# A change to a kernel

A Trainium2 kernel in raw Bass. Each change is traced through the code before it is run; then its result is given, and at the end why.

## The inputs

From the reference program:

~~~python
kernel_name = 'mk_flamingo_gated_d1_seqx_r4_fe80a8'
~~~

The reference program's inputs, by name, type and shape:

~~~text
x: float32 [32, 112, 256]
ctx_1024: float32 [32, 375, 256]
mask_BxS2_bk0: bool [32, 375]
g_xattn: float32 [1]
g_ffn: float32 [1]
L0_xattn_kv_gate: float32 []
L0_xattn_gamma_media: float32 [256]
L0_xattn_beta_media: float32 [256]
L0_xattn_gamma_lat: float32 [256]
L0_xattn_beta_lat: float32 [256]
L0_xattn_Wq: float32 [256, 512]
L0_xattn_Wk: float32 [256, 512]
L0_xattn_Wv: float32 [256, 512]
L0_xattn_Wout: float32 [512, 256]
L0_ffn_conf_w: float32 [8, 256]
L0_ffn_conf_b: float32 [8]
L0_ffn_gate_w: float32 [8, 1024, 256]
L0_ffn_up_w: float32 [8, 1024, 256]
L0_ffn_down_w: float32 [8, 256, 1024]
L0_ffn_wealth: float32 [8]
~~~

## The kernel

This version passes the check below. Parts that the changes do not touch are left out, as marked.

~~~python
from contextlib import ExitStack
import concourse.bass as bass
from concourse import mybir
F32 = mybir.dt.float32
F32R = mybir.dt.float32r
F16 = mybir.dt.float16
I32 = mybir.dt.int32
U8 = mybir.dt.uint8
ALU = mybir.AluOpType
ACT = mybir.ActivationFunctionType
AX = mybir.AxisListType
P = 128
B, S, D = 32, 112, 256
SC = 375
CJ, CP = 3, 125
KD = D // P
H, DH = 8, 64
INNER = H * DH
# ... lines 19 to 24 left out
E, I = 8, 1024
# ... lines 26 to 33 left out
SLOTS = 3
# ... lines 35 to 37 left out
TOK = B * S
PAIRS = B // 2
CAP = TOK + P
NT = (2 * TOK + E * (P - 1)) // P
XROWS = E * CAP + P
XW = D + 2
WCOL = 3 * KD * I
# ... lines 45 to 51 stand in the diff
    ctx = ExitStack()
    with ctx:
        def sem(name):
            return ctx.enter_context(nc.semaphore(name))
# ... lines 56 to 61 left out
        gates = sb("gates", [P, 2], F32)
        minus_half = sb("minus_half", [P, 4], F32)
        counts = sb("counts", [S, E], F32)
        turn = sb("turn", [1, 64], F32)
        before = sb("before", [1, E, E], F32)
# ... lines 67 to 71 left out
        pad_row_f = sb("pad_row_f", [1, E], F32)
        pad_row_i = sb("pad_row_i", [1, E], I32)
# ... lines 74 to 80 left out
        reg_off = sb("reg_off", [1, E], F32)
        padrows = sb("padrows", [P, XW], F32)
# ... lines 83 to 98 left out
        confb = sb("confb", [S, 2, E], F32, pa)
# ... lines 100 to 107 left out
        regoff_b = sb("regoff_b", [S, E], F32, pa)
        first_pref = sb("first_pref", [S, E], F32, pa)
        tok_id = sb("tok_id", [S, 2], F32, pa)
# ... lines 111 to 136 left out
        ex = sb("ex", [S, 2, E], F32, pa)
        bids = sb("bids", [S, 2, E], F32, pa)
        tmp = sb("tmp", [S, 2, E], F32, pa)
        top = sb("top", [S, 2, 2], F32, pa)
        pick = sb("pick", [S, 2], F32, pa)
        oh = sb("oh", [S, 2, 2, E], F32, pa)
        both = sb("both", [S, 2, E], F32, pa)
        gap = sb("gap", [S, 2], F32, pa)
        gexp = sb("gexp", [S, 2], F32, pa)
        w1 = sb("w1", [S, 2], F32, pa)
        wt = sb("wt", [S, 2, 2], F32, pa)
        slot = sb("slot", [S, 2, E], F32, pa)
        slot_c = sb("slot_c", [S, 2, 2], F32, pa)
# ... lines 150 to 162 left out
        rank_P = ptP[1][0:S, 0, S:P]
        tot_P = ptP[1][0:S, 1, S:S + E]
# ... lines 165 to 167 left out
        W2 = sb("W2", [P, SLOTS, 2, WCOL], F32R, pb)
# ... lines 169 to 182 left out
        s_carry = sem("s_carry")
        s_wld, s_cld, s_const, s_ident, s_pad0 = sem("s_wld"), sem("s_cld"), sem("s_const"), sem("s_ident"), sem("s_pad0")
        s_abs, s_reach, s_vsum, s_vch = sem("s_abs"), sem("s_reach"), sem("s_vsum"), sem("s_vch")
        s_wsplit, s_wready, s_gate, s_dconst = sem("s_wsplit"), sem("s_wready"), sem("s_gate"), sem("s_dconst")
        s_xc = [sem(f"s_xc{i}") for i in range(2)]
        s_mask = [sem(f"s_mask{i}") for i in range(2)]
        s_xres = [sem(f"s_xres{i}") for i in range(2)]
        s_x1st = [sem(f"s_x1st{i}") for i in range(2)]
        s_bn, s_mv, s_rch, s_rstd, s_z = sem("s_bn"), sem("s_mv"), sem("s_rch"), sem("s_rstd"), sem("s_z")
        s_piece, s_phi, s_plo = sem("s_piece"), sem("s_phi"), sem("s_plo")
        s_zhi, s_zsplit, s_madd = sem("s_zhi"), sem("s_zsplit"), sem("s_madd")
        s_sim, s_max, s_exp, s_pt = sem("s_sim"), sem("s_max"), sem("s_exp"), sem("s_pt")
        s_pthi, s_ptlo, s_pv = sem("s_pthi"), sem("s_ptlo"), sem("s_pv")
        s_rinv, s_ao, s_aot, s_aohi, s_aolo, s_y, s_x1 = [sem(n) for n in (
            "s_rinv", "s_ao", "s_aot", "s_aohi", "s_aolo", "s_y", "s_x1")]
        s_bn1, s_mv1, s_rch1, s_rs1, s_z2, s_z2t, s_z2c, s_logit, s_lg = [sem(n) for n in (
            "s_bn1", "s_mv1", "s_rch1", "s_rs1", "s_z2", "s_z2t", "s_z2c", "s_logit", "s_lg")]
# ... lines 200 to 206 stand in the diff
        s_at, s_athi, s_atlo, s_down, s_yw, s_add = [sem(n) for n in (
            "s_at", "s_athi", "s_atlo", "s_down", "s_yw", "s_add")]
        def need(eng, semaphore, count):
            if not isinstance(count, int) or count > 0:
                eng.wait_ge(semaphore, count)
        def apart(eng):
            eng.sem_inc(s_carry, 1)
        def holds(b, lo, hi):
            return lo <= b <= hi if isinstance(b, int) else True
        def seq(b, n):
            if isinstance(b, int) and b > B - 3 and n >= PK:
                n -= KD
# ... lines 219 to 224 stand in the diff
            def load_rows(b, p):
                need(sp, s_z, b - 1)
                apart(sp)
                bb = bass.ds(b, 1)
                sp.dma_start(xc[p][:, :, :], ctxt[bb, :, :].rearrange("a (p j) d -> (a p) j d", j=CJ)).then_inc(s_xc[p], 16)
                sp.dma_start(xl[p][:, :], x[bb, :, :].rearrange("a s d -> (a s) d")).then_inc(s_xc[p], 16)
            def load_mask(b, p):
                need(sp, s_madd, b - 1)
                apart(sp)
                sp.dma_start(mraw[p][:, :], mask[bass.ds(b, 1), :].to_broadcast([S, SC])).then_inc(s_mask[p], 16)
            def load_residual(b, p):
                need(sp, s_x1, b - 1)
                apart(sp)
                sp.dma_start(xres[p][:, :], x[bass.ds(b, 1), :, :].rearrange("a s d -> (a s) d")).then_inc(s_xres[p], 16)
            def store_x1(b, p):
                sp.wait_ge(s_x1, b + 1)
                apart(sp)
                sp.dma_start(out[bass.ds(b * S, S), :], x1[p][:, :]).then_inc(s_x1st[p], 16)
            def stage_weights(e, q):
                sp.wait_ge(s_wready, 1)
                need(sp, s_wlo, e * WPB + q)
                apart(sp)
                sp.dma_start(wstage, wffn[bass.ds(e, 1), :, q * WCH:(q + 1) * WCH].rearrange("a p c -> (a p) c")).then_inc(s_wst, 16)
            def put_weights(e, q):
                sp.wait_ge(s_wlo, e * WPB + q + 1)
                apart(sp)
                sp.dma_start(wsp[bass.ds(e, 1), :, :, q * WCH:(q + 1) * WCH].rearrange("a p h c -> (a p) h c"),
                             wparts[:, :, :].bitcast(F32)).then_inc(s_wput, 16)
            def turn_of(b, g, k):
                p = k % 2
                if holds(b, 0, B - 1):
                    load_rows(b, p)
                if holds(b, 1, B):
# ... lines 258 to 298 stand in the diff
            nc.gpsimd.memset(ones[:, :], 1.0).then_inc(s_ident, 1)
            nc.gpsimd.memset(minus_half[:, :], -0.5)
            for i in range(2):
# ... lines 302 to 307 left out
            nc.gpsimd.memset(counts[:, :], 0.0)
            nc.gpsimd.memset(padrows[:, :], 0.0).then_inc(s_ident, 1)
# ... lines 310 to 318 left out
            pool.dma_start(xs[E * CAP:E * CAP + P, :], padrows[:, :]).then_inc(s_pad0, 16)
            pool.dma_start(out[TOK:TOK + P, :], padrows[:, 0:D]).then_inc(s_pad0, 16)
            def rstd(b):
                chain = [0]
                def link(ins):
                    chain[0] += 1
                    ins.then_inc(s_rch, 1)
                    pool.wait_ge(s_rch, b * 5 + chain[0])
                    apart(pool)
# ... lines 328 to 336 left out
                nc.gpsimd.tensor_tensor(lat, lat, rs_t[:, 2:3], ALU.mult).then_inc(s_rstd, 1)
            def rows_lo(b, p):
                pool.wait_ge(s_zhi, b + 1)
                apart(pool)
                nc.gpsimd.tensor_tensor(zTs[p][:, 1, :, :], zT[:, :, :], zTs[p][:, 0, :, :].bitcast(F32), ALU.subtract).then_inc(s_zsplit, 1)
            def mask_bias(b, p):
# ... lines 343 to 345 left out
                nc.gpsimd.tensor_scalar(madd[p][:, 0:SC].rearrange("q (j r) -> q j r", j=CJ),
                                        mraw[p][:, :].rearrange("q (r j) -> q j r", j=CJ),
                                        NEG, None, ALU.mult).then_inc(s_madd, 1)
            def rstd1(b):
                pool.wait_ge(s_mv1, b + 1)
                apart(pool)
                nc.gpsimd.tensor_scalar(rs1[:, 0:1], mv1[:, 1:2], EPS, None, ALU.add).then_inc(s_rch1, 1)
# ... lines 353 to 355 left out
            def split_weights(b):
                pool.wait_ge(s_wst, 16 * (b + 1) if isinstance(b, int) else b * 16 + 16)
                need(pool, s_wput, b * 16)
                apart(pool)
                nc.gpsimd.tensor_copy(wparts[:, 0, :], wstage).then_inc(s_whi, 1)
                pool.wait_ge(s_whi, b + 1)
                apart(pool)
                nc.gpsimd.tensor_tensor(wparts[:, 1, :], wstage, wparts[:, 0, :].bitcast(F32), ALU.subtract).then_inc(s_wlo, 1)
            def copy_rows(b, p, pair):
                pool.wait_ge(s_z2, b + 1)
                need(pool, s_scat, pair * 64)
# ... lines 367 to 369 left out
            def scatter(pair):
# ... lines 371 to 373 left out
                for p in range(2):
                    for c in range(2):
                        pool.indirect_dma_start(xs[:, :], bass.IndirectOffsetOnAxis(ap=slot_i[:, c, p:p + 1], axis=0),
                                                zrow[:, p, c, :], None).then_inc(s_scat, 16)
            def load_count(b, p, step):
# ... lines 379 to 384 stand in the diff
                    rows_lo(b + 2, p)
                if holds(b, 0, B - 4):
# ... lines 387 to 398 stand in the diff
            rstd(1)
            rows_lo(1, 1)
            rstd(2)
            body(0, 0)
            body(1, 1)
            with pool.Fori(1, PAIRS - 2) as j:
# ... lines 405 to 408 left out
            def load_tile(t, k):
                row = pool.value_load(t_row_i[0:1, t:t + 1] if isinstance(t, int) else t_row_i[0:1, bass.ds(t, 1)],
                                      min_val=0, max_val=E * CAP)
                pool.dma_start(xt[k][:, :], xs[bass.ds(row, P), :]).then_inc(s_xt[k], 16)
            def add_tile(t, k):
                pool.wait_ge(s_yw, t + 1)
                apart(pool)
                pool.indirect_dma_start(out[:, :], bass.IndirectOffsetOnAxis(ap=xt[k][:, D:D + 1].bitcast(I32), axis=0),
                                        ysb[k % 2][:, :], None, compute_op=ALU.add).then_inc(s_add, 16)
            def step(t, k):
# ... lines 419 to 421 left out
                if holds(t, 0, NT - 3):
                    load_tile(t + 2, (k + 2) % 4)
                if holds(t, 1, NT):
                    add_tile(t - 1, (k - 1) % 4)
            pool.wait_ge(s_tab, 1)
# ... lines 427 to 436 stand in the diff
                for k in range(4):
                    step(j * 4 + (3 + k), (3 + k) % 4)
            for t in range(59, NT + 1):
# ... lines 440 to 442 left out
        def _(act):
# ... lines 444 to 449 left out
            act.dma_start(confb[:, :, :].rearrange("p a e -> p (a e)"), confbw[0:1, :].to_broadcast([S, 2 * E])).then_inc(s_cld, 16)
            act.wait_ge(s_cld, 64)
            nc.scalar.activation(gates[:, :], scal_sb[:, 0:2], ACT.Tanh).then_inc(s_gate, 1)
# ... lines 453 to 457 left out
            def rows_out(b):
                need(act, s_zsplit, b)
# ... lines 460 to 466 left out
            def piece_hi(b, p, n):
# ... lines 468 to 471 left out
                elif n < PV_:
# ... lines 473 to 476 left out
            def exps(b, p, h):
                n = b * H + h
                act.wait_ge(s_max, n + 1)
                need(act, s_pt, n - 1)
                nc.scalar.activation(pr[h % 2][:, :], ms[h % 2][:, :], ACT.Exp, bias=nmax[p][:, h:h + 1], scale=-1.0,
                                     accum_out=rsum[p][:, h:h + 1]).then_inc(s_exp, 1)
            def probs_hi(b, h):
                n = b * H + h
                act.wait_ge(s_pt, n + 1)
                need(act, s_pv, n - 1)
                nc.scalar.activation(pT[h % 2][:, 0, :, 0:S], ptP[h % 2][0:KR, :, 0:S], ACT.Copy, scale=P_TOP).then_inc(s_pthi, 1)
# ... lines 488 to 493 left out
            def route_exps(pair):
                act.wait_ge(s_lg, pair * 2 + 2)
                nc.scalar.activation(ex[:, :, :], lg[:, :, :], ACT.Exp, scale=-1.0).then_inc(s_rexp, 1)
            def route_gap(pair):
                act.wait_ge(s_oh, pair + 1)
# ... lines 499 to 509 stand in the diff
                            rows_out(b + 2)
                        if h == 2:
                            rows_hi(b + 2, p)
# ... lines 513 to 527 stand in the diff
            for n in range(NPIECE):
                if n == PZ:
                    rows_out(1)
                    rows_hi(1, 1)
                elif n != PZ + 1:
# ... lines 533 to 535 left out
            with act.Fori(1, PAIRS - 2) as j:
# ... lines 537 to 543 left out
            def silu(t, i):
                act.wait_ge(s_gu, t * 2 + (i + 1))
                need(act, s_act, (t - 1) * 2 + (i + 1))
                nc.scalar.activation(sg[i][:, :], gP[i][:, :], ACT.Silu).then_inc(s_silu, 1)
            def act_hi(t, q, i):
                act.wait_ge(s_at, t * 2 + (i + 1))
                need(act, s_down, t)
                nc.scalar.activation(aT[q][i][:, 0, :, :], aP[i][:, :, :], ACT.Copy).then_inc(s_athi, 1)
            def weigh(t, k):
                act.wait_ge(s_down, t + 2)
                need(act, s_add, (t - 1) * 16)
                nc.scalar.activation(ysb[k % 2][:, :], yP[:, :], ACT.Copy, scale=xt[k][:, D + 1:D + 2]).then_inc(s_yw, 1)
            def step(t, k):
# ... lines 557 to 563 left out
                if holds(t, 0, NT - 1):
                    silu(t, 1)
                if holds(t, 0, NT - 1):
# ... lines 567 to 572 stand in the diff
            for t in range(3):
                step(t, t % 4)
            with act.Fori(0, 14) as j:
# ... lines 576 to 580 left out
        def _(dve):
# ... lines 582 to 584 left out
            nc.vector.tensor_scalar(reg_off[:, :], iot[0:1, 0:E], float(CAP), None, ALU.mult)
            nc.vector.tensor_copy(tok_id[:, 0:1], iot[0:S, 0:1])
            nc.vector.tensor_scalar(tok_id[:, 1:2], iot[0:S, 0:1], float(S), None, ALU.add)
            nc.vector.tensor_scalar(padrows[:, D:D + 1].bitcast(I32), iot[:, 0:1], float(TOK), None, ALU.add).then_inc(s_dconst, 1)
            for e in range(E):
                nc.vector.memset(regoff_b[:, e:e + 1], float(e * CAP))
                nc.vector.memset(first_pref[:, e:e + 1], float(E - e))
            dve.wait_ge(s_cld, 64)
            nc.vector.tensor_scalar(lnkv[:, :, :], lnv[:, 2:4, :], scal_sb[:, 2:3], None, ALU.mult).then_inc(s_reach, 1)
# ... lines 594 to 598 left out
            for i in (0, 1, 3):
                nc.vector.tensor_tensor(ws[:, 1, i, :], wr[:, i, :], ws[:, 0, i, :].bitcast(F32), ALU.subtract)
            dve.wait_ge(s_abs, 1)
            def vlink(n, ins):
                ins.then_inc(s_vch, 1)
# ... lines 604 to 624 left out
            nc.vector.tensor_scalar(gates[:, 0:1], gates[:, 0:1], vmax[:, :], None, ALU.mult).then_inc(s_wready, 1)
# ... lines 626 to 641 left out
            def norm_rows(b, p):
# ... lines 643 to 646 left out
                nc.vector.tensor_scalar(z[0:S, 3, :], xl[p][:, :], mv[0:S, 3, 0:1], rs[0:S, 3:4], ALU.subtract, ALU.mult).then_inc(s_z, 1)
            def latents_out(b):
                need(dve, s_zsplit, b)
                for k in range(KD):
# ... lines 651 to 653 left out
                    nc.vector.tensor_scalar(zT[:, k, QC:QC + S], src, lnv[:, 2, k:k + 1], lnv[:, 3, k:k + 1], ALU.mult, ALU.add).then_inc(s_plo, 1)
            def piece_lo(b, p, n):
# ... lines 656 to 664 left out
                nc.vector.tensor_tensor(o, i, hi, ALU.subtract).then_inc(s_plo, 1)
            def masked_max(b, p, h):
# ... lines 667 to 672 left out
                nc.vector.tensor_tensor_reduce(out=ms[h % 2][:, :], in0=simP[h % 2][0:S, 0:NK], in1=madd[p][:, :], scale=-SCALE,
                                               scalar=3.0e38, op0=ALU.add, op1=ALU.min, accum_out=nmax[p][:, h:h + 1]).then_inc(s_max, 1)
            def probs_lo(b, h):
                n = b * H + h
                dve.wait_ge(s_pthi, n + 1)
                nc.vector.scalar_tensor_tensor(out=pT[h % 2][:, 1, :, 0:S], in0=ptP[h % 2][0:KR, :, 0:S], scalar=P_TOP,
                                               in1=pT[h % 2][:, 0, :, 0:S], op0=ALU.mult, op1=ALU.subtract).then_inc(s_ptlo, 1)
            def heads_out(b, p):
                dve.wait_ge(s_pv, b * H + H)
                nc.vector.reciprocal(rinv[:, :], rsum[p][:, :]).then_inc(s_rinv, 1)
                dve.wait_ge(s_rinv, b + 1)
                need(dve, s_aot, b)
                nc.vector.tensor_tensor(ao[:, :].rearrange("p (h d) -> p h d", h=H), oP[0:S, :].rearrange("p (h d) -> p h d", h=H),
                                        rinv[:, :].unsqueeze(2).to_broadcast([S, H, DH]), ALU.mult).then_inc(s_ao, 1)
            def heads_out_lo(b):
                dve.wait_ge(s_aohi, b + 1)
                nc.vector.tensor_tensor(aoT[:, 1, :, :], aoT_P, aoT[:, 0, :, :].bitcast(F32), ALU.subtract).then_inc(s_aolo, 1)
            def residual(b, p):
                dve.wait_ge(s_y, b + 1)
                dve.wait_ge(s_xres[p], load_count(b, p, 16))
                need(dve, s_x1st[p], load_count(b, p, 16) - 16)
                nc.vector.scalar_tensor_tensor(out=x1[p][:, :], in0=y_P, scalar=gates[0:S, 0:1], in1=xres[p][:, :],
                                               op0=ALU.mult, op1=ALU.add).then_inc(s_x1, 1)
                dve.wait_ge(s_x1, b + 1)
                nc.vector.bn_stats(bn1[:, :], x1[p][:, :]).then_inc(s_bn1, 1)
                dve.wait_ge(s_bn1, b + 1)
                need(dve, s_rs1, b)
                apart(dve)
                nc.vector.bn_aggr(mv1[:, :], bn1[:, :]).then_inc(s_mv1, 1)
            def norm2(b, p):
                dve.wait_ge(s_rs1, b + 1)
                need(dve, s_zcopy, b - 1)
                nc.vector.tensor_scalar(z2[p][:, :], x1[p][:, :], mv1[:, 0:1], rs1[:, 1:2], ALU.subtract, ALU.mult).then_inc(s_z2, 1)
            def per_expert(ap):
                return ap.unsqueeze(1).to_broadcast([S, 2, E])
# ... lines 708 to 799 stand in the diff
                need(dve, s_rexp, pair)
                nc.vector.tensor_tensor(lg[:, p, :], lg_P, confb[:, 0, :], ALU.add).then_inc(s_lg, 1)
            norm_stats(0, 0)
# ... lines 803 to 806 left out
            for n in range(NPIECE):
                if n == PZ:
                    latents_out(1)
                elif n != PZ + 1:
# ... lines 811 to 814 left out
            body(1, 1)
            with dve.Fori(1, PAIRS - 2) as j:
                body(j * 2, 0, j)
# ... lines 818 to 828 stand in the diff
            tlink(nc.vector.tensor_copy(nt_f[:, :], nt_i[:, :]))
# ... lines 830 to 837 stand in the diff
            tlink(nc.vector.tensor_scalar(t_exp_i[:, :], t_exp[:, :], float(E - 1), None, ALU.min))
            tlink(nc.vector.tensor_scalar(jump[:, :], nt_f[:, :], -float(P), float(CAP), ALU.mult, ALU.add))
            tlink(nc.vector.tensor_tensor(past_jump[:, :, :], past[:, :, :], jump[:, :].unsqueeze(1).to_broadcast([1, 64, E]), ALU.mult))
            tlink(nc.vector.tensor_reduce(t_row[:, :], past_jump[:, :, :], AX.X, ALU.add))
            tlink(nc.vector.scalar_tensor_tensor(out=t_row[:, :], in0=turn[:, :], scalar=float(P), in1=t_row[:, :], op0=ALU.mult, op1=ALU.add))
            nc.vector.tensor_scalar(t_row_i[:, :], t_row[:, :], float(E * CAP), None, ALU.min).then_inc(s_tab, 1)
            def tile_lo(t, q):
                dve.wait_ge(s_xthi, t + 1)
                nc.vector.tensor_tensor(xT[q][:, 1, :, :], xP[:, :, :], xT[q][:, 0, :, :].bitcast(F32), ALU.subtract).then_inc(s_xtlo, 1)
            def gated(t, i):
                dve.wait_ge(s_silu, t * 2 + (i + 1))
                need(dve, s_at, (t - 1) * 2 + (i + 1))
                nc.vector.tensor_tensor(act_h[i][:, :], uP[i][:, :], sg[i][:, :], ALU.mult).then_inc(s_act, 1)
            def act_lo(t, q, i):
                dve.wait_ge(s_athi, t * 2 + (i + 1))
                nc.vector.tensor_tensor(aT[q][i][:, 1, :, :], aP[i][:, :, :], aT[q][i][:, 0, :, :].bitcast(F32), ALU.subtract).then_inc(s_atlo, 1)
# ... lines 854 to 865 left out
            dve.wait_ge(s_scat, 64 * PAIRS)
# ... lines 867 to 875 left out
        def _(pe):
# ... lines 877 to 920 left out
            def probs_T(b, h):
                n = b * H + h
                pe.wait_ge(s_exp, n + 1)
                need(pe, s_ptlo, n - 1)
                for c in range(KC):
                    last = nc.tensor.transpose(ptP[h % 2][0:KR, c, 0:S], pr[h % 2][:, c * KR:(c + 1) * KR], ident[0:S, 0:S])
                last.then_inc(s_pt, 1)
            def values(b, p, h):
                n = b * H + h
                pe.wait_ge(s_ptlo, n + 1)
                if h == 0:
                    pe.wait_ge(s_plo, seq(b - 1, NPIECE))
                    need(pe, s_ao, b)
                product(oP[:, h * DH:(h + 1) * DH], lambda k, a: pT[h % 2][:, a, k, :],
                        lambda k, a: v[p][:, a, k, h * DH:(h + 1) * DH], KC).then_inc(s_pv, 1)
# ... lines 936 to 945 left out
            def norm2_T(b, p):
                pe.wait_ge(s_z2, b + 1)
                for k in range(KD):
                    last = nc.tensor.transpose(z2T_P[:, k, :], z2[p][:, k * P:(k + 1) * P], ident[0:S, 0:S])
                last.then_inc(s_z2t, 1)
            def confidences(b):
                pe.wait_ge(s_z2c, b + 1)
                need(pe, s_lg, b)
                for k in range(KD):
                    last = nc.tensor.matmul(lg_P, z2T[:, k, :], confT[:, k, :], start=k == 0, stop=k == KD - 1)
                last.then_inc(s_logit, 1)
            def ranks(b, pair):
                pe.wait_ge(s_oh, pair + 1)
                pe.wait_ge(s_ptlo, b * H + 2 if holds(b, 0, B - 1) else B * H)
                nc.tensor.matmul(rank_P[:, 0:E], earlier[:, :], both[:, 0, :], start=True, stop=True)
                nc.tensor.matmul(rank_P[:, E:2 * E], earlier[:, :], both[:, 1, :], start=True, stop=False)
                nc.tensor.matmul(rank_P[:, E:2 * E], ones[0:S, 0:S], both[:, 0, :], start=False, stop=True)
                nc.tensor.matmul(tot_P, ones[0:S, 0:S], both[:, 0, :], start=True, stop=False)
                nc.tensor.matmul(tot_P, ones[0:S, 0:S], both[:, 1, :], start=False, stop=True).then_inc(s_rank, 1)
            def body(b, p, pair=None):
                for h in range(H):
# ... lines 967 to 995 stand in the diff
                last = nc.tensor.matmul(fP[0][:, 0:INNER], ones[:, :], absw[:, k * INNER:(k + 1) * INNER], start=k == 0, stop=k == KD - 1)
            last.then_inc(s_vsum, 1)
            pe.wait_ge(s_wready, 1)
            rows_T(0)
            for n in range(NPIECE):
                if n == PZ:
                    rows_T(1)
                elif n != PZ + 1:
# ... lines 1004 to 1006 left out
            with pe.Fori(1, PAIRS - 2) as j:
# ... lines 1008 to 1011 left out
            def tile_T(t, k):
                pe.wait_ge(s_xt[k], t // 4 * 16 + 16 if isinstance(t, int) else (t - k) * 4 + 16)
                need(pe, s_xtlo, t)
# ... lines 1015 to 1017 left out
            def weights_of(slot_, a, off, n):
                return W2[:, bass.ds(slot_, 1), a, off:off + n].rearrange("p s c -> p (s c)")
            def gate_up(t, q, i, slot_):
                if i == 0:
                    pe.wait_ge(s_xtlo, t + 1)
                need(pe, s_act, (t - 1) * 2 + (i + 1))
# ... lines 1024 to 1027 left out
            def act_T(t, i):
                pe.wait_ge(s_act, t * 2 + (i + 1))
                need(pe, s_atlo, (t - 1) * 2 + (i + 1))
# ... lines 1031 to 1033 left out
            def down(t, q, slot_):
                pe.wait_ge(s_atlo, t * 2 + 2)
                need(pe, s_yw, t)
                product(yP[:, :], lambda k, a: aT[q][k // 4][:, a, k % 4, :],
                        lambda k, a: weights_of(slot_, a, WD + k * D, D), IB).then_inc(s_down, 1)
            def expert_of(t):
                ap = t_exp_i[0:1, t:t + 1] if isinstance(t, int) else t_exp_i[0:1, bass.ds(t, 1)]
                return pe.value_load(ap, min_val=0, max_val=E - 1)
# ... lines 1042 to 1048 stand in the diff
                if holds(t, 0, NT - 2):
                    tile_T(t + 1, (k + 1) % 4)
                if holds(t, 0, NT - 1):
                    gate_up(t, q, 1, slot_)
# ... lines 1053 to 1056 left out
            def steps(last_slot, turns):
                for t, k in turns:
                    e = slot_ = None
                    if holds(t, 0, NT - 1):
                        e = expert_of(t)
                        slot_ = e % SLOTS
                    step(t, k, e, slot_, last_slot)
                    last_slot = slot_
            pe.wait_ge(s_tab, 1)
# ... lines 1066 to 1068 left out
            with pe.Fori(0, 14) as j:
                steps(expert_of(j * 4 + 2) % SLOTS, [(j * 4 + (3 + k), (3 + k) % 4) for k in range(4)])
            steps(expert_of(58) % SLOTS, [(t, t % 4) for t in range(59, NT + 1)])
# ... lines 1072 to 1100 left out
~~~

## The check

Each version is built for the chip and then run in the instruction-level simulator with its race detector on. The run must end, and the outputs must be finite and agree with the reference within bounds. A version can fail by a data race, a semaphore race, a deadlock, NaN or inf, wrong values, a read of memory that it has not written, or a refusal by the build. The simulator fills memory that was never written with NaN and refuses most reads of bytes that still belong to an earlier tile.

## Change 1, to the kernel above

~~~diff
--- before.py
+++ after.py
@@ -45,7 +45,9 @@
 WG, WU, WD = 0, KD * I, 2 * KD * I
 WPB = B // E
 WCH = WCOL // WPB
+WLD = 6
 RCHAIN = 26
+CHOOSE_AT = {2: (2, 2, 1), 3: (2, 2, 1), 4: (2, 1, 1)}
 def build(nc, x, ctxt, mask, scal, lnw, wqkv, wout, confw, confbw, wffn, out):
     xs = nc.dram_tensor("routed_rows", (XROWS, XW), F32).ap()
     wsp = nc.dram_tensor("split_experts", (E, P, 2, WCOL), F32).ap()
@@ -200,7 +202,7 @@
         s_rexp, s_route, s_oh, s_gexp, s_rank, s_slots, s_zcopy, s_scat = [sem(n) for n in (
             "s_rexp", "s_route", "s_oh", "s_gexp", "s_rank", "s_slots", "s_zcopy", "s_scat")]
         s_wst, s_whi, s_wlo, s_wput = sem("s_wst"), sem("s_whi"), sem("s_wlo"), sem("s_wput")
-        s_tab, s_tabch, s_padw, s_wld2 = sem("s_tab"), sem("s_tabch"), sem("s_padw"), sem("s_wld2")
+        s_padr, s_tab, s_tabch, s_padw, s_wld2 = [sem(n) for n in ("s_padr", "s_tab", "s_tabch", "s_padw", "s_wld2")]
         s_xt = [sem(f"s_xt{i}") for i in range(4)]
         s_xtp, s_xthi, s_xtlo, s_gu, s_silu, s_act = [sem(n) for n in (
             "s_xtp", "s_xthi", "s_xtlo", "s_gu", "s_silu", "s_act")]
@@ -219,6 +221,10 @@
             return b * NPIECE + (PRO + n)
         def zseq(b, k):
             return k if isinstance(b, int) and b == 0 else seq(b - 2, PZ + k)
+        def put_pads(eng, experts):
+            for e in experts:
+                r = eng.value_load(pad_row_i[0:1, e:e + 1], min_val=0, max_val=E * CAP - P)
+                eng.dma_start(xs[bass.ds(r, P), :], padrows[:, :]).then_inc(s_padw, 16)
         block = ctx.enter_context(nc.Block())
         @block.sync
         def _(sp):
@@ -258,41 +264,45 @@
                     load_mask(b - 1, 1 - p)
                 if holds(b, 4, B + 3):
                     load_residual(b - 4, p)
+                if holds(b, 5, B + 4):
+                    store_x1(b - 5, 1 - p)
+                if holds(b, 4, B + 3):
                     put_weights(g - 1, k)
                 if holds(b, 3, B + 2):
                     stage_weights(g if k == WPB - 1 else g - 1, (k + 1) % WPB)
-                if holds(b, 6, B + 5):
-                    store_x1(b - 6, p)
             for b in range(2 * WPB):
                 turn_of(b, b // WPB, b % WPB)
             with sp.Fori(2, E) as g:
                 for k in range(WPB):
                     turn_of(g * WPB + k, g, k)
-            for b in range(B, B + 6):
+            for b in range(B, B + 4):
                 turn_of(b, b // WPB, b % WPB)
             def load_expert(e):
-                sp.dma_start(W2[:, e % SLOTS, :, :].bitcast(F32), wsp[e, :, :, :]).then_inc(s_wld2, 16)
+                step_ = WCOL // WLD
+                for c in range(WLD):
+                    need(sp, s_wld2, 16 * (e * WLD + c))
+                    sp.dma_start(W2[:, e % SLOTS, :, c * step_:(c + 1) * step_].bitcast(F32),
+                                 wsp[e, :, :, c * step_:(c + 1) * step_]).then_inc(s_wld2, 16)
             sp.wait_ge(s_wput, 16 * B)
             sp.wait_ge(s_pv, H * (B - 1))
             sp.wait_ge(s_plo, seq(B - 2, NPIECE))
             load_expert(0)
+            turn_of(B + 4, E + 1, 0)
+            sp.wait_ge(s_padr, 1)
+            put_pads(sp, range(0, E // 2))
             sp.wait_ge(s_pv, H * B)
             load_expert(1)
             sp.wait_ge(s_tab, 1)
             sp.wait_ge(s_scat, 64 * PAIRS)
-            for e in range(E):
-                r = sp.value_load(pad_row_i[0:1, e:e + 1], min_val=0, max_val=E * CAP - P)
-                sp.dma_start(xs[bass.ds(r, P), :], padrows[:, :]).then_inc(s_padw, 16)
             sp.wait_ge(s_x1st[0], 16 * PAIRS)
             sp.wait_ge(s_x1st[1], 16 * PAIRS)
             load_expert(2)
             for e in range(SLOTS, E):
-                sp.wait_ge(s_wld2, 16 * e)
                 last = sp.value_load(tile_end_i[0:1, e - SLOTS:e - SLOTS + 1], min_val=0, max_val=NT)
                 sp.wait_ge(s_down, last + 1)
                 apart(sp)
                 load_expert(e)
-            sp.wait_ge(s_wld2, 16 * E)
+            sp.wait_ge(s_wld2, 16 * WLD * E)
         @block.gpsimd
         def _(pool):
             nc.gpsimd.memset(ident[:, :], 0.0).then_inc(s_ident, 1)
@@ -379,6 +389,8 @@
                 return (b // 2 + 1) * step if isinstance(b, int) else (b - p) * (step // 2) + step
             def body(b, p, j=None):
                 tail_pair = (b - 1) // 2 if isinstance(b, int) else (j - 1 if p == 0 else j)
+                if isinstance(b, int) and b == B - 1:
+                    split_weights(b)
                 if holds(b, 0, B - 2):
                     mask_bias(b + 1, 1 - p)
                 if holds(b, 0, B - 3):
@@ -387,12 +399,12 @@
                     rstd(b + 3)
                 if holds(b, 1, B):
                     rstd1(b - 1)
+                if holds(b, 0, B - 2):
+                    split_weights(b)
                 if p == 1 and holds(b, 3, B + 1):
                     scatter((b - 3) // 2 if isinstance(b, int) else j - 1)
                 if holds(b, 1, B):
                     copy_rows(b - 1, 1 - p, tail_pair)
-                if holds(b, 0, B - 1):
-                    split_weights(b)
             mask_bias(0, 0)
             rstd(0)
             rows_lo(0, 0)
@@ -427,10 +439,10 @@
             pool.wait_ge(s_scat, 64 * PAIRS)
             pool.wait_ge(s_padw, 16 * E)
             pool.wait_ge(s_pad0, 32)
+            load_tile(0, 0)
+            load_tile(1, 1)
             pool.wait_ge(s_x1st[0], 16 * PAIRS)
             pool.wait_ge(s_x1st[1], 16 * PAIRS)
-            load_tile(0, 0)
-            load_tile(1, 1)
             for t in range(3):
                 step(t, t % 4)
             with pool.Fori(0, 14) as j:
@@ -499,11 +511,9 @@
                 nc.scalar.activation(gexp[:, :], gap[:, :], ACT.Exp).then_inc(s_gexp, 1)
             def body(b, p, pair=None):
                 for h in range(H):
-                    if holds(b, 0, B - 1):
-                        exps(b, p, h)
-                    if h == 3 and holds(b, 1, B):
+                    if h == 4 and holds(b, 1, B):
                         heads_out_hi(b - 1)
-                    if h == 6 and holds(b, 1, B):
+                    if h == 7 and holds(b, 1, B):
                         norm2_out(b - 1)
                     if holds(b, 0, B - 3):
                         if h == 1:
@@ -513,15 +523,17 @@
                     if holds(b, 0, B - 2):
                         for n in SLOT_PIECES.get(h, []):
                             piece_hi(b + 1, 1 - p, n)
-                    if h == 0 and holds(b, 1, B):
-                        probs_hi(b - 1, H - 1)
-                    if h > 0 and holds(b, 0, B - 1):
-                        probs_hi(b, h - 1)
+                    if h < 2 and holds(b, 1, B):
+                        probs_hi(b - 1, H - 2 + h)
+                    if h >= 2 and holds(b, 0, B - 1):
+                        probs_hi(b, h - 2)
+                    if holds(b, 0, B - 1):
+                        exps(b, p, h)
                     if p == 1 and holds(b, 3, B + 1):
                         pair_ = (b - 3) // 2 if isinstance(b, int) else pair
-                        if h == 0:
+                        if h == 1:
                             route_exps(pair_)
-                        if h == 3:
+                        if h == 5:
                             route_gap(pair_)
             rows_out(0)
             rows_hi(0, 0)
@@ -567,6 +579,8 @@
                     act_hi(t, q, 0)
                 if holds(t, 1, NT):
                     weigh(t - 1, (k - 1) % 4)
+            act.wait_ge(s_padr, 1)
+            put_pads(act, range(E // 2, E))
             act.wait_ge(s_tab, 1)
             act.wait_ge(s_scat, 64 * PAIRS)
             tile_hi(0, 0)
@@ -708,92 +722,126 @@
             def per_batch(ap):
                 return ap.unsqueeze(2).to_broadcast([S, 2, E])
             chain = [0]
-            def link(ins, pair):
+            def after_last(pair):
+                need(dve, s_route, pair * RCHAIN + chain[0])
+            def link(ins):
                 chain[0] += 1
                 ins.then_inc(s_route, 1)
-                dve.wait_ge(s_route, pair * RCHAIN + chain[0])
-            def route_choose(pair, c):
-                if c == 0:
+            def choose(pair, n):
+                if n == 0:
                     chain[0] = 0
                     dve.wait_ge(s_rexp, pair + 1)
-                    link(nc.vector.tensor_scalar(tmp[:, :, :], ex[:, :, :], 1.0, None, ALU.add), pair)
-                    link(nc.vector.reciprocal(bids[:, :, :], tmp[:, :, :]), pair)
-                    link(nc.vector.tensor_tensor(bids[:, :, :], bids[:, :, :], per_expert(confb[:, 1, :]), ALU.mult), pair)
+                    link(nc.vector.tensor_scalar(tmp[:, :, :], ex[:, :, :], 1.0, None, ALU.add))
+                    return
+                after_last(pair)
+                c, m = (0, n - 3) if n < 8 else (1, n - 9)
+                if n == 1:
+                    link(nc.vector.reciprocal(bids[:, :, :], tmp[:, :, :]))
+                elif n == 2:
+                    link(nc.vector.tensor_tensor(bids[:, :, :], bids[:, :, :], per_expert(confb[:, 1, :]), ALU.mult))
+                elif n == 8:
+                    link(nc.vector.scalar_tensor_tensor(out=bids[:, :, :], in0=oh[:, 0, :, :], scalar=-3.0e38, in1=bids[:, :, :],
+                                                        op0=ALU.mult, op1=ALU.add))
+                elif m == 0:
+                    link(nc.vector.tensor_reduce(top[:, c, :], bids[:, :, :], AX.X, ALU.max))
+                elif m == 1:
+                    link(nc.vector.tensor_tensor(tmp[:, :, :], bids[:, :, :], per_batch(top[:, c, :]), ALU.is_equal))
+                elif m == 2:
+                    link(nc.vector.tensor_tensor(tmp[:, :, :], tmp[:, :, :], per_expert(first_pref[:, :]), ALU.mult))
+                elif m == 3:
+                    link(nc.vector.tensor_reduce(pick[:, :], tmp[:, :, :], AX.X, ALU.max))
                 else:
-                    link(nc.vector.scalar_tensor_tensor(out=bids[:, :, :], in0=oh[:, 0, :, :], scalar=-3.0e38, in1=bids[:, :, :],
-                                                        op0=ALU.mult, op1=ALU.add), pair)
-                link(nc.vector.tensor_reduce(top[:, c, :], bids[:, :, :], AX.X, ALU.max), pair)
-                link(nc.vector.tensor_tensor(tmp[:, :, :], bids[:, :, :], per_batch(top[:, c, :]), ALU.is_equal), pair)
-                link(nc.vector.tensor_tensor(tmp[:, :, :], tmp[:, :, :], per_expert(first_pref[:, :]), ALU.mult), pair)
-                link(nc.vector.tensor_reduce(pick[:, :], tmp[:, :, :], AX.X, ALU.max), pair)
-                link(nc.vector.tensor_tensor(oh[:, c, :, :], per_expert(first_pref[:, :]), per_batch(pick[:, :]), ALU.is_equal), pair)
-                if c == 0:
-                    return
-                nc.vector.tensor_tensor(gap[:, :], top[:, 1, :], top[:, 0, :], ALU.subtract)
-                nc.vector.tensor_tensor(both[:, :, :], oh[:, 0, :, :], oh[:, 1, :, :], ALU.add).then_inc(s_oh, 1)
+                    link(nc.vector.tensor_tensor(oh[:, c, :, :], per_expert(first_pref[:, :]), per_batch(pick[:, :]), ALU.is_equal))
+                if n == 13:
+                    after_last(pair)
+                    nc.vector.tensor_tensor(gap[:, :], top[:, 1, :], top[:, 0, :], ALU.subtract)
+                    nc.vector.tensor_tensor(both[:, :, :], oh[:, 0, :, :], oh[:, 1, :, :], ALU.add).then_inc(s_oh, 1)
+            def route_rank(pair):
+                dve.wait_ge(s_rank, pair + 1)
+                link(nc.vector.tensor_tensor(tmp[:, :, :], rank_P.rearrange("p (a e) -> p a e", a=2), per_expert(counts[:, :]), ALU.add))
+                after_last(pair)
+                link(nc.vector.tensor_tensor(counts[:, :], counts[:, :], tot_P, ALU.add))
             def route_weights(pair):
                 dve.wait_ge(s_gexp, pair + 1)
-                link(nc.vector.tensor_scalar(w1[:, :], gexp[:, :], 1.0, None, ALU.add), pair)
-                link(nc.vector.reciprocal(w1[:, :], w1[:, :]), pair)
-                link(nc.vector.tensor_scalar(wt[:, 0, :], w1[:, :], gates[0:S, 1:2], None, ALU.mult), pair)
-                link(nc.vector.tensor_tensor(wt[:, 1, :], wt[:, 0, :], gexp[:, :], ALU.mult), pair)
-            def route_rank(pair):
-                dve.wait_ge(s_rank, pair + 1)
-                link(nc.vector.tensor_tensor(tmp[:, :, :], rank_P.rearrange("p (a e) -> p a e", a=2), per_expert(counts[:, :]), ALU.add), pair)
-                link(nc.vector.tensor_tensor(counts[:, :], counts[:, :], tot_P, ALU.add), pair)
+                link(nc.vector.tensor_scalar(w1[:, :], gexp[:, :], 1.0, None, ALU.add))
+                after_last(pair)
+                link(nc.vector.tensor_tensor(slot[:, :, :], tmp[:, :, :], per_expert(regoff_b[:, :]), ALU.add))
+                link(nc.vector.reciprocal(w1[:, :], w1[:, :]))
+                after_last(pair)
+                link(nc.vector.tensor_scalar(wt[:, 0, :], w1[:, :], gates[0:S, 1:2], None, ALU.mult))
+                after_last(pair)
+                link(nc.vector.tensor_tensor(wt[:, 1, :], wt[:, 0, :], gexp[:, :], ALU.mult))
             def route_place(pair):
-                link(nc.vector.tensor_tensor(slot[:, :, :], tmp[:, :, :], per_expert(regoff_b[:, :]), ALU.add), pair)
+                after_last(pair)
                 need(dve, s_scat, pair * 64)
                 for c in range(2):
-                    link(nc.vector.tensor_tensor(tmp[:, :, :], oh[:, c, :, :], slot[:, :, :], ALU.mult), pair)
-                    link(nc.vector.tensor_reduce(slot_c[:, c, :], tmp[:, :, :], AX.X, ALU.add), pair)
+                    link(nc.vector.tensor_tensor(tmp[:, :, :], oh[:, c, :, :], slot[:, :, :], ALU.mult))
                     nc.vector.tensor_copy(zrow[:, :, c, D:D + 1].bitcast(I32), tok_id[:, :].unsqueeze(2))
                     nc.vector.tensor_copy(zrow[:, :, c, D + 1:D + 2], wt[:, c, :].unsqueeze(2))
+                    after_last(pair)
+                    link(nc.vector.tensor_reduce(slot_c[:, c, :], tmp[:, :, :], AX.X, ALU.add))
+                after_last(pair)
                 nc.vector.tensor_copy(slot_i[:, :, :], slot_c[:, :, :]).then_inc(s_slots, 1)
-                link(nc.vector.tensor_scalar(tok_id[:, :], tok_id[:, :], float(2 * S), None, ALU.add), pair)
+                link(nc.vector.tensor_scalar(tok_id[:, :], tok_id[:, :], float(2 * S), None, ALU.add))
                 assert chain[0] == RCHAIN, chain[0]
+            def pad_rows():
+                after_last(PAIRS - 1)
+                tlink(nc.vector.tensor_tensor(pad_row_f[:, :], counts[0:1, :], reg_off[:, :], ALU.add))
+                nc.vector.tensor_copy(pad_row_i[:, :], pad_row_f[:, :]).then_inc(s_padr, 1)
+            tchain = [0]
+            def tlink(ins):
+                tchain[0] += 1
+                ins.then_inc(s_tabch, 1)
+                dve.wait_ge(s_tabch, tchain[0])
             def body(b, p, j=None):
-                tail_pair = (b - 1) // 2 if isinstance(b, int) else (j - 1 if p == 0 else j)
                 for h in range(H):
                     routing = p == 1 and holds(b, 3, B + 1)
                     if routing:
                         pair_ = (b - 3) // 2 if isinstance(b, int) else j - 1
+                    def choose_some(point):
+                        if routing and h in CHOOSE_AT:
+                            done = sum(sum(CHOOSE_AT[i]) for i in CHOOSE_AT if i < h) + sum(CHOOSE_AT[h][:point])
+                            for n in range(done, done + CHOOSE_AT[h][point]):
+                                choose(pair_, n)
                     if holds(b, 0, B - 1):
                         masked_max(b, p, h)
-                    if h == 2 and holds(b, 1, B):
+                    if h == 3 and holds(b, 1, B):
                         heads_out(b - 1, 1 - p)
-                    if h == 3 and holds(b, 1, B):
-                        heads_out_lo(b - 1)
+                    choose_some(0)
+                    if h == 0 and holds(b, 2, B + 1):
+                        logits(b - 2, p, (b - 2) // 2 if isinstance(b, int) else j - 1)
                     if h == 1 and holds(b, 0, B - 3):
                         latents_out(b + 2)
                     if holds(b, 0, B - 2):
                         for n in SLOT_PIECES.get(h, []):
                             piece_lo(b + 1, 1 - p, n)
-                    if h == 0 and holds(b, 1, B):
-                        probs_lo(b - 1, H - 1)
-                    if h == 4 and routing:
+                    if h == 4 and holds(b, 1, B):
+                        heads_out_lo(b - 1)
+                    if h == 6 and holds(b, 1, B):
+                        norm2(b - 1, 1 - p)
+                    choose_some(1)
+                    if h == 5 and routing:
                         if holds(b, 0, B - 1):
-                            dve.wait_ge(s_pthi, b * H + h)
-                        route_weights(pair_)
+                            dve.wait_ge(s_pthi, b * H + (h - 1))
                         route_rank(pair_)
-                    if h > 0 and holds(b, 0, B - 1):
-                        probs_lo(b, h - 1)
-                    if holds(b, 1, B):
-                        if h == 4:
-                            residual(b - 1, 1 - p)
-                        if h == 5:
-                            norm2(b - 1, 1 - p)
-                        if h == 7:
-                            logits(b - 1, 1 - p, tail_pair)
+                    if h < 2 and holds(b, 1, B):
+                        probs_lo(b - 1, H - 2 + h)
+                    if h >= 2 and holds(b, 0, B - 1):
+                        probs_lo(b, h - 2)
+                    choose_some(2)
+                    if h == 5 and isinstance(b, int) and b == B + 1:
+                        pad_rows()
+                    if h == 5 and holds(b, 1, B):
+                        residual(b - 1, 1 - p)
                     if holds(b, 0, B - 4):
                         if h == 3:
                             norm_stats(b + 3, 1 - p)
-                        if h == 6:
+                        if h == 7:
                             norm_rows(b + 3, 1 - p)
                     if routing:
-                        if h in (1, 2):
-                            route_choose(pair_, h - 1)
-                        if h == 5:
+                        if h == 6:
+                            route_weights(pair_)
+                        if h == 7:
                             route_place(pair_)
             def logits(b, p, pair):
                 dve.wait_ge(s_logit, b + 1)
@@ -818,11 +866,6 @@
                 body(j * 2 + 1, 1, j)
             for b in range(B - 4, B + 2):
                 body(b, b % 2)
-            tchain = [0]
-            def tlink(ins):
-                tchain[0] += 1
-                ins.then_inc(s_tabch, 1)
-                dve.wait_ge(s_tabch, tchain[0])
             cnt = counts[0:1, :]
             tlink(nc.vector.tensor_scalar(nt_i[:, :], cnt, float(P - 1), None, ALU.add))
             tlink(nc.vector.tensor_scalar(nt_i[:, :], nt_i[:, :], P.bit_length() - 1, None, ALU.arith_shift_right))
@@ -830,8 +873,6 @@
             tlink(nc.vector.tensor_tensor(nt_cum[:, :, :], before[:, :, :], nt_f[:, :].unsqueeze(1).to_broadcast([1, E, E]), ALU.mult))
             tlink(nc.vector.tensor_reduce(tile_end[:, :], nt_cum[:, :, :], AX.X, ALU.add))
             tlink(nc.vector.tensor_copy(tile_end_i[:, :], tile_end[:, :]))
-            tlink(nc.vector.tensor_tensor(pad_row_f[:, :], cnt, reg_off[:, :], ALU.add))
-            tlink(nc.vector.tensor_copy(pad_row_i[:, :], pad_row_f[:, :]))
             tlink(nc.vector.tensor_tensor(past[:, :, :], turn[:, :].unsqueeze(2).to_broadcast([1, 64, E]),
                                           tile_end[:, :].unsqueeze(1).to_broadcast([1, 64, E]), ALU.is_ge))
             tlink(nc.vector.tensor_reduce(t_exp[:, :], past[:, :, :], AX.X, ALU.add))
@@ -967,29 +1008,30 @@
                     if holds(b, 0, B - 1):
                         sims(b, p, h)
                     if holds(b, 1, B):
-                        if h == 3:
+                        if h == 4:
                             heads_T(b - 1)
-                        if h == 4:
+                        if h == 5:
                             out_proj(b - 1)
-                        if h == 6:
-                            norm2_T(b - 1, 1 - p)
-                        if h == 7:
-                            confidences(b - 1)
                     if h == 1 and holds(b, 0, B - 3):
                         rows_T(b + 2)
                     if holds(b, 0, B - 2):
                         for n in SLOT_PIECES.get(h, []):
                             piece(b + 1, 1 - p, n)
-                    if h == 0 and holds(b, 1, B):
-                        probs_T(b - 1, H - 1)
-                    if h == 4 and p == 1 and holds(b, 3, B + 1):
+                    if h < 2 and holds(b, 1, B):
+                        probs_T(b - 1, H - 2 + h)
+                    if h == 5 and p == 1 and holds(b, 3, B + 1):
                         ranks(b, (b - 3) // 2 if isinstance(b, int) else pair)
-                    if h > 0 and holds(b, 0, B - 1):
-                        probs_T(b, h - 1)
-                    if h < 2 and holds(b, 1, B):
-                        values(b - 1, 1 - p, H - 2 + h)
                     if h >= 2 and holds(b, 0, B - 1):
-                        values(b, p, h - 2)
+                        probs_T(b, h - 2)
+                    if h < 3 and holds(b, 1, B):
+                        values(b - 1, 1 - p, H - 3 + h)
+                    if h >= 3 and holds(b, 0, B - 1):
+                        values(b, p, h - 3)
+                    if holds(b, 1, B):
+                        if h == 6:
+                            norm2_T(b - 1, 1 - p)
+                        if h == 7:
+                            confidences(b - 1)
             pe.wait_ge(s_const, 1)
             pe.wait_ge(s_vch, 5)
             for k in range(KD):
@@ -1042,7 +1084,7 @@
             def step(t, k, e, slot_, last_slot):
                 q = k % 2
                 if holds(t, 0, NT - 1):
-                    pe.wait_ge(s_wld2, e * 16 + 16)
+                    pe.wait_ge(s_wld2, e * (16 * WLD) + 16 * WLD)
                     gate_up(t, q, 0, slot_)
                 if holds(t, 1, NT):
                     act_T(t - 1, 1)
~~~

### Trace

1. The diff, hunk by hunk.
- Constants: WLD = 6, CHOOSE_AT.
- `s_padr` and `put_pads`: `pad_row_i`, `padrows`, `xs`, `s_padw`.
- SP turns: `store_x1` goes from b-6 to b-5, the tail ends at B+3, and turn B+4 follows `load_expert(0)`. Expert loads become six chained chunks on `s_wld2`.
- Pool: `split_weights` moves before `scatter`, and tiles 0 and 1 load before the `s_x1st` waits.
- ACT: `probs_hi` lags two heads, `exps` moves behind it, and the head, norm and route calls move. ACT writes four pads.
- DVE: the routing chain is cut into `choose` steps with `after_last`. `logits` moves to the next body's h=0, and residual and norm work moves. `pad_rows` comes early.
- PE: `probs_T` lags two, `values` lags three, and `ranks` sits at h=5. It waits for 96 per expert.

2. Do the chunks cover an expert? WCOL = 3*2*1024 = 6144 and `step_` = 1024, six times. Chunk c of expert e waits for 16*(6e+c), which is exactly everything earlier, so only one increment is in flight. PE waits `e * (16 * WLD) + 16 * WLD`: 96 for expert 0, 768 for expert 7. SP ends on 768. The counts agree.

3. SP turns. In turn b the parity of b-5 is 1-p, as passed. Turn 36 runs with g=9, k=0, so only `store_x1(31, 1)` holds.
- Could a middle trip deadlock? Pool `split_weights(b)` in body b needs stage b, issued in turn b+3. Before it, that turn needs `s_x1` >= b-1 (residual(b-2), body b-1) and `s_wlo` >= b (split(b-1), body b-1). Both are earlier.
- Residual(b-1) needs the load in turn b+3 and the store of b-3 in turn b+2, both reachable.
- Split 31 opens body 31. Its stage is in turn 34, which needs residual(29) and split(30). No cycle.

4. `load_expert(0)` used to follow turn 36's `s_x1` >= 32. It now follows `s_x1` >= 31, `s_wput` 512, `s_pv` >= 248 and `s_plo` at seq(30, NPIECE). Does W2 slot 0 overlay a buffer still live in body 31 or later? The arena layout is in left-out lines. Batch 30's values and batch 31's pieces are complete, but output weights or masks there would race. The printed lines show no overlap, so this stays a risk. Expert 1 still waits for `s_pv` 256, and slot 2 for `s_tab`, `s_scat` and both `s_x1st`.

5. Head pipeline, global head n.
- Slot n: DVE max(n), then ACT exps(n), which needs `s_pt` >= n-1, that is `probs_T(n-2)`, PE slot n.
- Slot n+2: PE `probs_T(n)` needs exps(n) and `s_ptlo` >= n-1, from DVE slot n.
- ACT `probs_hi(n)` needs `s_pv` >= n-1, that is values(n-2), PE slot n+1, which needs `probs_lo(n-2)`, DVE slot n.
- Every edge points backward or within a slot in consistent order.
- Batch edge: values(b-1,7) is in h=2. `heads_out(b-1)` at h=3 waits for 8b. PE values(b,0) at h=3 waits for `s_ao` >= b. The oP bank is ordered. Body 32 finishes probs 6 and 7 and values 5, 6 and 7.

6. The `ptP[1]` bank holds `rank_P` and `tot_P`. Is the unchanged `s_ptlo` >= 8b+2 still enough? In h=5 `ranks` precedes `probs_T(b,3)`; the last user of that bank is head 1, whose `probs_lo` gives 8b+2. DVE `route_rank` then waits `s_pthi` >= 8b+4, which follows ACT's read of head 3. PE's next write there, head 5, needs `s_ptlo` >= 8b+4 from `probs_lo(b,3)`, issued by DVE after both rank reads. The bank stays exclusive. The score transposes use columns below 112, so the ranks survive. In body 33 `ranks` waits for 256 and no probabilities follow.

7. Tail chain in body b: heads_out h3, heads_T h4, hi and lo h4, out_proj h5, residual end of h5, rstd1, norm2 h6, norm2_T h6, norm2_out h7, confidences h7, logits in body b+1 at h0. Does late `logits` expose `lg_P`? The next confidences waits for `s_lg`. The next norm2_T waits for `s_z2`, which DVE issues after logits. `rows_T` and the pieces had no wait on `s_lg` before either, and `confidences` has none on `s_max`. The bank assignments themselves are not printed.

8. Pair indices: body 2j+1 runs logits(2j-1) with pair j-1, then route_exps(j-1) at h=1 waits `s_lg` >= 2j. Body 3: logits 0 (body 2) and 1 give 2. Body 33 does logits(31). Writing `lg` for pair 1 in body 4 waits `s_rexp` >= 1, given in body 3.

9. Does the chain reach 26? CHOOSE_AT sums to 5+5+4 = 14, one link each. Rank 2 makes 16, weights 5 make 21, place 4+1 make 26. Read-after-write pairs:
- tmp to bids, and each choose step: `after_last`.
- `slot` reads tmp after the wait for 17, past rank's 15.
- w1, wt0 and wt1 have waits between them.
- `slot_i` waits for 25.

In `route_place`, c=1 writes tmp right after the c=0 reduce reads it. Is this write-after-read harmful? The Trainium skill's VectorE page warns of stale reads after writes, while a next op starts after the pipe drains. The queue is strict FIFO, so the earlier read is ahead of the write.

10. `route_gap` at h=5 waits `s_oh` from DVE h=4, `route_weights` at h=6 waits `s_gexp`, and scatter waits for the slots of h=7. In Pool, copy_rows comes after scatter, as before; no DVE op of that body needs copy_rows(b-1), since norm2(b-1) wants `s_zcopy` >= b-2.

11. `pad_rows` in body 33, h=5, waits for 15*26+16, past the final counts update. `tchain` is defined before the bodies run, and later links continue from 1. `s_padr` covers `pad_row_i`, and `padrows` column D was written by the same DVE long before. `put_pads` gets experts 0-3 on SP and 4-7 on ACT; eight increments make 128, the only value Pool waits for.

12. Pads no longer wait for the last scatter. Can the rows meet? The pads of e cover [e*CAP+count, +128), its tokens lie below, and count+128 <= TOK+128 = CAP, so the next region is untouched. The order is free but the bytes are disjoint. A checker widening an indirect write to all of `xs` would object; no printed line shows that. Pool loads tiles only after `s_scat`, `s_padw` and `s_pad0`, and add_tile still comes after `s_x1st`.

13. V pieces of b+1 write `v[1-p]` while values(b-1,7) is one slot later. The guard is in left-out lines of `piece_hi`, and SLOT_PIECES is left out too.

14. Weighing: every printed count and wait closes. The riskiest new access is the early pad write beside the last scatters, closed by `CAP = TOK + P` and the final counts under `after_last(PAIRS - 1)`. The next is the earlier load of slot 0. Should a fault exist, a data race is likeliest. The forecast is a pass.

Verdict before the run: it passes the check (chance of passing: 75 in 100).

### Result

The version failed with a data race.

~~~text
RaceCondition: Single-core race (core 0)
WRITE(tmp) without proper synchronization with prior op READ(tmp) which is DVE instruction #346, but this WRITE is only synchronized with DVE instructions through #343.
Prior Instruction I-3359 : DVE TensorReduce wait:S[s_route]>=R[DVE_tmp_3356] out=[dt.float32@slot_c_set:[[4, 112], [1, 2]]] in=[dt.float32@tmp_set:[[16, 112], [8, 2], [1, 8]]] op=AluOpType.add axis=AxisListType.X  update:S[s_route]++1
Current Instruction I-3360 : DVE TensorTensor out=[dt.float32@tmp_set:[[16, 112], [1, 16]]] in=[dt.float32@oh_set+16:[[32, 112], [1, 16]], dt.float32@slot_set:[[16, 112], [1, 16]]] op=AluOpType.mult  update:S[s_route]++1
~~~

## Trying a fix

Step 9 of the trace noticed this pair of instructions but wrongly dismissed it. I-3360 is the c=1 product in `route_place`: it reads `oh_set+16` and writes `tmp`. I-3359, DVE instruction #346, is the c=0 reduce that reads `tmp`. The product for c=0 is #343, the two `zrow` copies are #344 and #345, and the wait before the reduce covers only #343. The old `link` waited after every increment. The changed `link` only increments, and the `after_last(pair)` behind the reduce stands outside the loop, so it runs after c=1 only. The c=1 product needs a wait for link 23. Indenting that call supplies it and keeps the wait for 25 before `slot_i`. The other printed rewrites of `tmp`, `bids`, `w1` and `wt` have such waits.

~~~diff
--- before.py
+++ after.py
@@ -781,5 +781,5 @@
                     after_last(pair)
                     link(nc.vector.tensor_reduce(slot_c[:, c, :], tmp[:, :, :], AX.X, ALU.add))
-                after_last(pair)
+                    after_last(pair)
                 nc.vector.tensor_copy(slot_i[:, :, :], slot_c[:, :, :]).then_inc(s_slots, 1)
                 link(nc.vector.tensor_scalar(tok_id[:, :], tok_id[:, :], float(2 * S), None, ALU.add))
~~~

After the c=0 reduce, the wait is for `pair * RCHAIN + 23`, which that reduce completes, so its read of `tmp` ends before the c=1 product. After c=1 it is for 25, as before. No increment is added, the chain still reaches 26, and every counted increment is earlier on DVE, so no deadlock arises. The run stopped at the first routed pair, so later faults, such as the earlier load of W2 slot 0 or the early pad writes, may still be hidden. Chance of passing: 72 in 100.

The patched version passed the check.

The pass confirms that the wait for link 23 before the c=1 product closes the reported race, and no second fault showed in the check; the patched version was not run on a chip. Moving one call into the loop cures the fault. It gives up the overlap of the c=0 reduce with the c=1 product; the rest of the change stands.

## Why change 1 failed

The rule is in the message: a DVE write must be synchronized with an earlier DVE read of the same bytes. Before the change, the `dve.wait_ge` that ended `link` did this. Whether a chip would be harmed is unclear (not run): the Trainium skill's VectorE page measures stale reads after same-engine writes, not this order, and says that an operation that is not held starts before the drain ends.

The trace in hindsight. Step 9 went wrong. It found the exact pair and closed it with "a next op starts after the pipe drains" and "The queue is strict FIFO". Issue order was taken for completion, and the same page's exception for operations that are not held was left out.

The step's list of waits holds only read-after-write pairs, and the one write-after-read pair that it raised was passed without a wait. The wait removed from `link` had covered both kinds.

Step 14's "every printed count and wait closes" falls with it. Its forecast of a data race, should a fault exist, named the right kind. The two accesses it ranked riskiest, the early pad write and the earlier load of slot 0, are unchanged in the patched version, which passed.

Step 4 also misnames a turn: the old wait for `s_x1` at 32 came from turn 37, since `store_x1(b - 6, p)` reaches batch 31 there. That does not affect the result.

To carry over. When a wait after every operation of a same-engine chain is replaced by selective waits, check each reused scratch buffer for a read followed by an overwrite, across loop trips too, as well as for a write followed by a read. In this run the checker did not accept DVE queue order for the overwrite after the read.
